# A change to a kernel

A Trainium2 kernel in Tile. Each change is traced through the code before it is run; then its result is given, and at the end why.

## The inputs

From the reference program:

~~~python
kernel_name = 'mk_gnn_resnorm_d4_gnn_r8_44db38'
~~~

The reference program's inputs, by name, type and shape:

~~~text
x: float32 [6250, 128]
src: int32 [100000]
dst: int32 [100000]
edge_attr_128: float32 [100000, 128]
edge_type_3: int32 [100000]
edge_weight: float32 [100000]
L0_gnn_u: float32 [64, 128]
L0_gnn_W0: float32 [128, 384]
L0_gnn_b0: float32 [128]
L0_gnn_W1: float32 [128, 128]
L0_gnn_b1: float32 [128]
L0_gnn_W2: float32 [128, 128]
L0_gnn_b2: float32 [128]
L0_gnn_g0: float32 [128]
L0_gnn_bt0: float32 [128]
L0_gnn_g1: float32 [128]
L0_gnn_bt1: float32 [128]
L0_gnn_g2: float32 [128]
L0_gnn_bt2: float32 [128]
L1_gnn_W: float32 [128, 128]
L1_gnn_b: float32 [128]
L2_gnn_Wmsg: float32 [3, 256, 128]
L2_gnn_bmsg: float32 [3, 128]
L2_gnn_Wupd: float32 [256, 128]
L2_gnn_bupd: float32 [128]
L2_gnn_gamma: float32 [128]
L2_gnn_beta: float32 [128]
L3_gnn_W: float32 [128, 128]
L3_gnn_b: float32 [128]
L3_gnn_gamma: float32 [128]
L3_gnn_beta: float32 [128]
~~~

## The kernel

This version passes the check below. Parts that the changes do not touch are left out, as marked.

~~~python
import math
from contextlib import ExitStack
import concourse.bass as bass
import concourse.tile as tile
from concourse import mybir
from concourse._compat import with_exitstack
from concourse.masks import make_identity
F32 = mybir.dt.float32
F16 = mybir.dt.float16
BF16 = mybir.dt.bfloat16
I32 = mybir.dt.int32
AF = mybir.ActivationFunctionType
OP = mybir.AluOpType
AX = mybir.AxisListType
N, E, D = 6250, 100000, 128
NW = 49
NP = NW * 128
NB = 13
CH = E // 128
ET = E - CH * 128
UN = 11
EPS = 1e-5
NBD, CB, NCH = 23, 34, 782
# ... lines 24 to 29 stand in the diff
TW = 640.0
SX = 1024.0
SY = 256.0
SWT = 4096.0
SA = 64.0
KGROUPS = [[0], [1, 2], [3, 4], [5]]
WB, RINGS = 4, ((8, 7, 14), (6, 6, 12))
PACE, PACEA, PSTART = 1.4, 0.08, 7
DF, SF, YB, PRE = (1.2, 0.93, 1.2), 1.0, 4, 20
BA = 6
NOSYNC = mybir.DependencyInfo(mybir.DependencyClass.NoSync, mybir.DependencyReason.DATA)
def quant(q, sg):
    q = min(max(q, 0.0), 1.0)
    return N * q * q + sg * 2.0 * N * q * math.sqrt(q * (1.0 - q) / E)
def window(c0, c1, sg=6.0, pad=3):
    lo = int(math.floor(quant(128.0 * c0 / E, -sg))) - pad
    hi = int(math.ceil(quant(128.0 * c1 / E, sg))) + pad + 1
    return max(lo, 0), min(hi, NP)
WIN = [window(c, c + 1) for c in range(NCH)]
WINB = [window(CB * b, CB * b + CB, 5.0) for b in range(NBD)]
def cols(x, k):
    return min(512, x - 512 * k)
def blocks(x):
    return (x + 511) // 512
def pairs(x, k):
    r = []
    for b in range(NBD):
        x0, x1 = max(WINB[b][0], 512 * k), min(WINB[b][1], 512 * k + 512, x)
        if x0 < x1:
            r.append((b, x0, x1))
    return r
def bands(x):
    return max(b for b in range(NBD) if WINB[b][0] < x) + 1
B1, B2, B3 = bands(X1), bands(X2), bands(X3)
def spans(ks):
    span = {}
    for k in ks:
# ... lines 67 to 85 left out
class Gnn:
    def __init__(self, ctx, tc, a, out):
        self.ctx, self.tc, self.nc, self.a, self.out = ctx, tc, tc.nc, a, out
        self.const = ctx.enter_context(tc.tile_pool(name="const", bufs=1))
        self.dram = ctx.enter_context(tc.tile_pool(name="dram", bufs=1, space=bass.MemoryType.DRAM))
    def setup(self):
        nc, tc, a = self.nc, self.tc, self.a
        c = self.const
        self.ident = c.tile([128, 128], F32, name="ident")
        make_identity(nc, self.ident)
    def load_weights(self, wt):
# ... lines 97 to 104 left out
        def brow(name, src):
            return load(name, bass.AP(tensor=src.tensor, offset=src.offset, ap=[[0, 128], [1, 128]]), [128, 128])
# ... lines 107 to 124 left out
    def prepare_weights(self, tile):
        nc, a, c, wt = self.nc, self.a, self.const, self.wt
        def tr(name, src, pool=c):
            p = tile()
            nc.tensor.transpose(p, src, self.ident)
# ... lines 130 to 144 left out
        for t in range(3):
            for k, dst in ((0, self.m2[:, t, :]), (1, self.p2[:, 1 + t, :])):
# ... lines 147 to 149 left out
                nc.scalar.copy(dst, p)
# ... lines 151 to 164 left out
        nc.vector.tensor_scalar(row[:, 0:512], lo, 2048.0, None, op0=OP.mult)
# ... lines 166 to 179 left out
    def load_x(self, pool):
        nc, a = self.nc, self.a
        self.xn = pool.tile([128, NW, 128], F32, name="xn")
        nc.vector.memset(self.xn[:, NW - 1, :], 0.0)
        nc.scalar.dma_start(self.xn[:, 0:NW - 1, :], a["x"][0:128 * (NW - 1)].rearrange("(w p) d -> p w d", p=128))
        nc.scalar.dma_start(self.xn[0:N - 128 * (NW - 1), NW - 1, :], a["x"][128 * (NW - 1):N])
    def x_block(self, wk, b, bufs=2):
        nc, a = self.nc, self.a
        k = min(4, NW - 4 * b)
        t = wk.tile([128, 4, 128], F32, name="xb", bufs=bufs)
        if b < NB - 1:
            nc.sync.dma_start(t, self.rows_ap(a["x"], b, k))
        else:
            nc.vector.memset(t[:, 0, :], 0.0)
            nc.sync.dma_start(t[0:N - 512 * b, 0, :], a["x"][512 * b:N])
        return t[:, 0:k, :]
    def transpose_block(self, ps, wk, b, bufs=2, x=None):
        nc = self.nc
        k = min(4, NW - 4 * b)
        if x is None:
            x = self.xn[:, 4 * b:4 * b + k, :]
        p = ps.tile([128, 512], F32, name="xtr", bufs=1)
        for j in range(k):
            nc.tensor.transpose(p[:, 128 * j:128 * j + 128], x[:, j, :], self.ident)
        t = wk.tile([128, 512], F32, name="xt", bufs=bufs)
        nc.scalar.copy(t[:, 0:128 * k], p[:, 0:128 * k])
        return t
    def bcast(self, p, col, b):
        for j in range(min(4, NW - 4 * b)):
            self.nc.tensor.transpose(p[:, 128 * j:128 * j + 128],
                                     col[:, 4 * b + j:4 * b + j + 1].to_broadcast([128, 128]), self.ident)
    def rsqrt(self, wk, r, v):
        nc = self.nc
        f = v.shape[1]
        t = wk.tile([128, 4, 4], F32, name="rsq", bufs=6)
        i, h, b = t[:, 0, 0:f].bitcast(I32), t[:, 1, 0:f], t[:, 2, 0:f]
        nc.vector.tensor_scalar(h, v, EPS, None, op0=OP.add)
        nc.vector.tensor_scalar(i, h.bitcast(I32), 1, None, op0=OP.arith_shift_right)
        nc.vector.tensor_scalar(r.bitcast(I32), i, -1.0, 1597463007.0, op0=OP.mult, op1=OP.add)
        for _ in range(3):
# ... lines 220 to 226 stand in the diff
        for j in range(k):
            nc.vector.bn_stats(s[:, j, :], y[:, j, :])
        for j in range(k):
            nc.vector.bn_aggr(mv[:, j, :], s[:, j, :])
        r = wk.tile([128, 4], F32, name="lnr", bufs=6)
        if table:
            nc.vector.tensor_scalar(r[:, 0:k], mv[:, 0:k, 1], EPS, None, op0=OP.add)
            nc.scalar.activation(r[:, 0:k], r[:, 0:k], AF.Sqrt)
            nc.vector.reciprocal(r[:, 0:k], r[:, 0:k])
        else:
            self.rsqrt(wk, r[:, 0:k], mv[:, 0:k, 1])
# ... lines 238 to 244 stand in the diff
                                        op0=OP.subtract, op1=OP.mult)
    def rows_ap(self, d, b, k):
        return d[512 * b:512 * b + 128 * k].rearrange("(j p) d -> p j d", p=128)
    def stats_block(self, wk, b):
        nc = self.nc
        k = min(4, NW - 4 * b)
        s = slice(4 * b, 4 * b + k)
        st, f3 = self.st[:, s], self.f3[:, s]
        nc.vector.tensor_scalar(st[:, :, 5], st[:, :, 0], 1.0, None, op0=OP.max)
        nc.vector.tensor_copy(st[:, :, 11], st[:, :, 5])
        nc.vector.tensor_scalar(st[:, :, 10], st[:, :, 5], SX, None, op0=OP.mult)
        nc.vector.reciprocal(st[:, :, 5], st[:, :, 5])
        nc.vector.tensor_mul(f3, st[:, :, 1:4], st[:, :, 5:6].to_broadcast([128, k, 3]))
        nc.vector.tensor_scalar(st[:, :, 6], st[:, :, 4], 1.0, None, op0=OP.add)
        m = wk.tile([128, 2, 4], F32, name="dm")
        nc.vector.tensor_scalar(m[:, 0, :k], st[:, :, 6], 0.0, None, op0=OP.is_gt)
        nc.vector.tensor_scalar(m[:, 1, :k], m[:, 0, :k], -1.0, 1.0, op0=OP.mult, op1=OP.add)
        nc.vector.tensor_mul(st[:, :, 6], st[:, :, 6], m[:, 0, :k])
        nc.vector.tensor_add(st[:, :, 6], st[:, :, 6], m[:, 1, :k])
        nc.scalar.activation(st[:, :, 6], st[:, :, 6], AF.Sqrt)
        nc.vector.reciprocal(st[:, :, 6], st[:, :, 6])
        nc.vector.tensor_mul(st[:, :, 6], st[:, :, 6], m[:, 0, :k])
        nc.vector.tensor_scalar(st[:, :, 8], st[:, :, 5], 1.0 / SX, None, op0=OP.mult)
        nc.vector.tensor_scalar(st[:, :, 9], st[:, :, 5], 1.0 / SY, None, op0=OP.mult)
        nc.vector.tensor_scalar(st[:, :, 7], st[:, :, 6], SX, None, op0=OP.mult)
    def self_l1(self, wk, b, acc, cd):
        nc = self.nc
        k = min(4, NW - 4 * b)
        x = self.xn[:, 4 * b:4 * b + k, :]
        for j in range(k):
            xs = wk.tile([128, 128], F32, name="n1x")
            nc.scalar.activation(xs, x[:, j, :], AF.Copy, scale=self.st[:, 4 * b + j, cd:cd + 1])
            nc.tensor.matmul(acc[:, 128 * j:128 * j + 128], xs, self.ident, start=False, stop=False,
                             skip_group_check=True)
    def node_l1(self, ps, wk, b, acc, cs):
        nc = self.nc
        k = min(4, NW - 4 * b)
        x = self.xn[:, 4 * b:4 * b + k, :]
# ... lines 283 to 288 left out
        for j in range(k):
            nc.vector.scalar_tensor_tensor(y[:, j, :], q[:, j, :], self.st[:, 4 * b + j, cs:cs + 1], self.l1b,
                                           op0=OP.mult, op1=OP.add)
        nc.vector.scalar_tensor_tensor(y[:, 0:k], y[:, 0:k], 0.0, x, op0=OP.max, op1=OP.add)
        self.ln(wk, x, y, k, act=True)
    def self_l2(self, ps, wk, b, xt):
# ... lines 295 to 297 left out
        for j in range(k):
# ... lines 299 to 302 left out
            for t in range(3):
                nc.vector.scalar_tensor_tensor(y[:, j, :], p[:, 1 + t, :], self.f3[:, 4 * b + j, t:t + 1],
                                               y[:, j, :], op0=OP.mult, op1=OP.add)
        return y
    def node_l2(self, ps, wk, b, q, sc, y):
        nc = self.nc
        k = min(4, NW - 4 * b)
        for j in range(k):
            nc.vector.scalar_tensor_tensor(y[:, j, :], q[:, j, :], self.st[:, 4 * b + j, sc:sc + 1], y[:, j, :],
                                           op0=OP.mult, op1=OP.add)
        self.ln(wk, y, y, k, act=True, table=False)
        gb = self.l2gam[:, None, :].to_broadcast([128, k, 128])
        bb = self.l2bet[:, None, :].to_broadcast([128, k, 128])
        nc.vector.tensor_mul(y[:, 0:k], y[:, 0:k], gb)
        nc.vector.tensor_add(y[:, 0:k], y[:, 0:k], bb)
        nc.scalar.activation(y[:, 0:k], y[:, 0:k], AF.Gelu)
        xb = self.xn[:, 4 * b:4 * b + k, :]
        nc.vector.scalar_tensor_tensor(y[:, 0:k], xb, 2.0, y[:, 0:k], op0=OP.mult, op1=OP.add)
        self.ln(wk, xb, y, k, act=True, table=False)
    def turn(self, ps, wk, b, agg):
        q = ps.tile([128, 4, 128], F32, name="n2q", bufs=1)
        for j in range(min(4, NW - 4 * b)):
            self.nc.tensor.transpose(q[:, j, :], agg[:, 128 * j:128 * j + 128], self.ident)
        return q
    def dinv_row(self, ps, wk, scale=1.0):
        nc = self.nc
        p = ps.tile([128, 512], F32, name="xtr", bufs=1)
        nc.tensor.transpose(p[0:NW, 0:128], self.st[:, :, 6], self.ident)
        t = wk.tile([NW, 128], F32, name="dvt", bufs=1)
        nc.scalar.activation(t, p[0:NW, 0:128], AF.Copy, scale=scale)
        nc.sync.dma_start(self.dvd.rearrange("o (w p) -> (o w) p", p=128), t)
    def store_x3(self, z, b, k, d, c):
        nc = self.nc
        for j in range(k):
            nc.scalar.activation(z[:, j, :], self.xn[:, 4 * b + j, :], AF.Copy, scale=self.st[:, 4 * b + j, c:c + 1])
        nc.sync.dma_start(self.rows_ap(d, b, k), z[:, 0:k])
    def node_l3(self, ps, wk, b, agg, h):
        nc = self.nc
        w = min(512, NP - 512 * b)
        z = wk.tile([128, 512], F32, name="n3z")
        dv = wk.tile([128, 512], F32, name="n3dv")
        nc.sync.dma_start(dv[:, :w], bass.AP(tensor=self.dvd.tensor, offset=self.dvd.offset + 512 * b, ap=[[0, 128], [1, w]]))
        nc.vector.tensor_mul(z[:, :w], agg[:, :w], dv[:, :w])
        p = ps.tile([128, 512], F32, name="n3", bufs=1)
        nc.tensor.matmul(p[:, :w], self.l3w, z[:, :w], start=True, stop=True)
# ... lines 348 to 361 stand in the diff
        tok = self.atok if act else self.tok
        k = int((PACEA if act else PACE) * self.npace[act]) + (4 if act else 26) * PSTART
        self.npace[act] += 1
        if k < len(tok):
            self.tc.add_manual_dep(i.ins, tok[k].name, NOSYNC, reason="pace")
    def check(self, wk, v, bound, op):
        nc = self.nc
        p, f = v.shape
        t = wk.tile([128, 128], F32, name="ck")
        if isinstance(bound, float):
            nc.vector.tensor_scalar(t[:p, :f], v, bound, None, op0=op)
        else:
            nc.vector.tensor_tensor(t[:p, :f], v, bound, op=op)
        self.flag(t[:p, :f])
    def flag(self, v):
        p = v.shape[0]
        self.nc.vector.tensor_reduce(self.bad[:p, self.nbad:self.nbad + 1], v, axis=AX.X, op=OP.max)
        self.nbad += 1
    def front(self, sc):
        nc, tc, a, c = self.nc, self.tc, self.a, self.fc
        ident = self.ident
        self.idh = sc.tile([128, 128], F16, name="idh")
        nc.vector.tensor_copy(self.idh, ident)
        pi = c.tile([128, 3], I32, name="pi")
        nc.gpsimd.iota(pi[:, 0:1], pattern=[[0, 1]], base=0, channel_multiplier=1)
        nc.vector.tensor_scalar(pi[:, 1:2], pi[:, 0:1], 4, None, op0=OP.arith_shift_right)
        nc.vector.tensor_scalar(pi[:, 2:3], pi[:, 0:1], 15, None, op0=OP.bitwise_and)
        pf = c.tile([128, 3], F32, name="pf")
        nc.vector.tensor_copy(pf, pi)
        nc.vector.tensor_scalar(pf[:, 1:2], pf[:, 1:2], 1.0, None, op0=OP.add)
        nc.vector.tensor_scalar(pf[:, 2:3], pf[:, 2:3], 128.0, None, op0=OP.mult)
        self.io = c.tile([128, 648], F16, name="io")
        nc.gpsimd.iota(self.io, pattern=[[1, 648]], base=0, channel_multiplier=0, allow_small_or_imprecise_dtypes=True)
        self.iop = c.tile([128, 648, 2], F16, name="iop")
        nc.vector.tensor_copy(self.iop, self.io[:, :, None].to_broadcast([128, 648, 2]))
        self.iof = c.tile([128, 176], F32, name="iof")
        nc.vector.tensor_copy(self.iof, self.io[:, 0:176])
        self.U = sc.tile([128, 128], F16, name="U")
        nc.vector.tensor_scalar(self.U, self.io[:, 0:128], pf[:, 0:1], None, op0=OP.is_gt)
        self.sel = sc.tile([128, 67], F16, name="sel")
# ... lines 402 to 409 left out
        self.wsb = sc.tile([NW, 1], F32, name="wsb")
        nc.vector.tensor_scalar(self.wsb, pf[0:NW, 0:1], float(LROW), None, op0=OP.mult)
# ... lines 412 to 417 left out
        self.ws = sc.tile([128, NCH], F16, name="ws")
        self.V = sc.tile([128, NCH // 2, 2, 2], F16, name="V")
        self.VD = sc.tile([128, B1 * CB // 2, 3, 2], F16, name="VD")
        self.spill = {n: self.dram.tile([128, NCH, k], dt, name="sp" + n) for n, k, dt in SPILL}
        k1i = sc.tile([128, 3, CB], I32, name="k1i")
        nc.gpsimd.iota(k1i, pattern=[[0, 3], [8, CB]], base=0, channel_multiplier=0)
        self.k1 = sc.tile([128, 3 * CB], F32, name="k1")
        nc.vector.tensor_scalar(self.k1, k1i.rearrange("p a b -> p (a b)"), pf[:, 1:2], None, op0=OP.add)
# ... lines 426 to 428 left out
    def front_group(self, g, wk, ps):
        nc, a = self.nc, self.a
        ident, pf = self.ident, self.pf
# ... lines 432 to 437 left out
        nc.sync.dma_start(win[:, :, 0:R], bass.AP(tensor=a["const"].tensor, offset=a["const"].offset + 3 * NCH + r0,
# ... lines 439 to 444 left out
        for dst, nm in ((t[:, 0, :], "src"), (t[:, 1, :], "dst"), (t[:, 2, :], "edge_type_3"), (wf, "edge_weight")):
            nc.sync.dma_start(dst[:full], a[nm][r0 * 128:(r0 + full) * 128].rearrange("(r p) -> r p", p=128))
            if g == 7:
                nc.sync.dma_start(dst[full:R, 0:ET], a[nm][(r0 + full) * 128:E].rearrange("(r p) -> r p", p=ET))
# ... lines 449 to 452 left out
        nc.vector.scalar_tensor_tensor(f[:R, 5], f[:R, 2], float(NP), f[:R, 0], op0=OP.mult, op1=OP.add)
        pa = ps.tile([128, 512], F32, name="fr", bufs=1)
        pb = ps.tile([128, 512], F32, name="bk", bufs=1)
        def tr(p, q, src):
            o = p[:, 102 * q:102 * q + R]
            nc.tensor.transpose(o, src, ident[:R, :R])
# ... lines 459 to 466 left out
        nc.vector.tensor_scalar(Vv[:, 1], pr(tp), pf[:, 2:3], None, op0=OP.add)
# ... lines 468 to 480 left out
        nc.scalar.activation(one["wt"][:, 0:R], pw, AF.Copy, scale=SA)
        nc.scalar.activation(sta[:, 0:R, 3], pw, AF.Copy, scale=SWT)
        nc.vector.scalar_tensor_tensor(sta[:, 0:R, 4], pw, SWT, sta[:, 0:R, 3], op0=OP.mult, op1=OP.subtract)
        for n, k, dt in SPILL:
            nc.sync.dma_start(self.spill[n][:, sl, :], o[n][:, 0:R, :])
        if nd > 0:
            Dv = self.VD.rearrange("p c v i -> p v c i")[:, :, r0 // 2:(r0 + nd) // 2, :]
            nc.vector.tensor_scalar(db[:, :nd], db[:, :nd], 0.0, TW - 1.0, op0=OP.max, op1=OP.min)
            nc.vector.scalar_tensor_tensor(Dv[:, 0], pr(ty[:, :nd]), TW, pr(db[:, :nd]), op0=OP.mult, op1=OP.add)
            nc.vector.tensor_scalar(Dv[:, 0], Dv[:, 0], 1.0, None, op0=OP.add)
            nc.scalar.copy(Dv[:, 1], pr(sta[:, 0:nd, 3]))
            nc.scalar.copy(Dv[:, 2], pr(sta[:, 0:nd, 4]))
    def sort_to(self, n, w, ps):
        while self.nsort < n:
# ... lines 495 to 498 left out
            if self.pend is not None:
# ... lines 500 to 502 left out
    def sort_front(self, b, w, ps):
# ... lines 504 to 525 left out
        nc.vector.scalar_tensor_tensor(ixf, self.base[:, b:b + 1], float(LROW - 128), self.wsb, op0=OP.min, op1=OP.add)
# ... lines 527 to 529 left out
        for q in range(4):
            k = min(5, 17 - 5 * q)
            S = ps.tile([128, 5, NW, 2], F32, name="S")
            nc.tensor.matmul(S[:, 0:k], self.U, oh[:, 5 * q:5 * q + k], start=True, stop=False, skip_group_check=True)
            for j in range(2 * k):
                nc.tensor.matmul(S[:, j // 2, :, j % 2], self.idh[0:CB, 10 * q + j:10 * q + j + 1].to_broadcast([CB, 128]), Cs, start=False,
                                 stop=(j == 2 * k - 1), skip_group_check=True)
# ... lines 537 to 543 left out
    def sort_back(self, b, w, ps, oh, sl, ix):
# ... lines 545 to 547 left out
        for h0 in range(0, CB // 2, 6):
# ... lines 549 to 554 left out
            for v in range(NV):
                src = self.V[:, :, v] if v < 2 else self.VD[:, :, v - 2]
                self.token(nc.vector.tensor_tensor(pv[:, 0:n, v], oh[:, h0:h1],
                                                   src[:, 17 * b + h0:17 * b + h1, None, :].to_broadcast([128, n, NW, 2]),
                                                   op=OP.mult))
# ... lines 560 to 564 left out
        if b < B1:
# ... lines 566 to 574 left out
            nc.vector.scalar_tensor_tensor(cl[:, 1, 0:NW], gt[:, 2], -TW, cs[:, 2], op0=OP.mult, op1=OP.add)
            if b < B2:
                nc.vector.scalar_tensor_tensor(gt[:, 2], cs[:, 2], 0.0, gt[:, 0], op0=OP.is_gt, op1=OP.subtract)
                nc.vector.tensor_sub(gt[:, 3], gt[:, 0], gt[:, 1])
                nc.vector.scalar_tensor_tensor(self.celle[:, b, 0:NW], gt[:, 3], 65536.0, gt[:, 2], op0=OP.mult, op1=OP.add)
# ... lines 580 to 582 left out
        nc.vector.tensor_scalar(L[:, 0], cs[:, 0], 0.0, float(4352 * 128 * b), op0=OP.is_gt, op1=OP.mult)
        nc.vector.scalar_tensor_tensor(L[:, 1], cs[:, 0], 2048.0, cs[:, 1], op0=OP.mult, op1=OP.add)
        self.token(nc.vector.tensor_add(L[:, 0], L[:, 0], L[:, 1]))
        lp = ce[:, 256:384]
        nc.tensor.transpose(lp[0:NW, 0:128], L[:, 0], self.ident)
        li = w.tile([NW, 128], I32, name="li")
        self.token(nc.vector.tensor_copy(li, lp[0:NW, 0:128]))
        nc.gpsimd.indirect_dma_start(out=self.lst, out_offset=bass.IndirectOffsetOnAxis(ap=ix[:, 0:1], axis=0),
                                     in_=li, in_offset=None)
    def load_level(self, r, w, ps, w48=None):
        nc = self.nc
        n = NW - 1 if w48 is None else w48
        li = w.tile([NW, 128], I32, name="lvi", bufs=3)
        if w48 is None:
# ... lines 597 to 604 left out
        nc.tensor.transpose(p[:, 0:n], lf[0:n], self.ident[0:n, 0:n])
# ... lines 606 to 610 left out
        nc.vector.tensor_scalar(f[:, 0:n], Li[:, 1, 0:n], 0.0, 1000.0, op0=OP.is_equal, op1=OP.mult)
        ei = self.eix[:, :, r] if w48 is None else self.eix[:, NW - 1, r:r + n]
        sl = self.slv[:, 0:NW - 1, r] if w48 is None else self.slv[:, NW - 1, r:r + n]
        nc.vector.tensor_add(sl, f[:, 0:n], Li[:, 2, 0:n])
        nc.vector.tensor_scalar(ei[:, 0:n], Li[:, 1, 0:n], -16.0, 0.0, op0=OP.add, op1=OP.max)
    def l0_group(self, first_group, rs, wss, w, ps, after=None):
        nc, a = self.nc, self.a
        for t0 in range(0, len(wss), 3):
# ... lines 619 to 621 left out
            for j in range(k):
                ws = wss[t0 + j]
                oh = {}
                for q in range(0, len(rs), 4):
# ... lines 626 to 633 left out
                    for i in range(n):
# ... lines 635 to 637 left out
                        nc.gpsimd.indirect_dma_start(out=g[:, 0:128], out_offset=None, in_=a["edge_attr_128"],
                                                     in_offset=bass.IndirectOffsetOnAxis(ap=self.eix[:, ws, r:r + 1], axis=0))
                        nc.tensor.matmul(acc[:, j, 0:129], o[:, i // 2, :, i % 2], g[:, 0:129], start=first, stop=(r == rs[-1]),
                                         skip_group_check=True)
# ... lines 642 to 647 left out
            if after is not None:
                after(wss[t0] + k)
    def l0(self, xs, srt, h1, wt):
        nc, tc = self.nc, self.tc
        with tc.tile_pool(name="gat", bufs=2) as w, ExitStack() as pst:
            self.accp = pst.enter_context(tc.tile_pool(name="accp", bufs=2, space=bass.MemoryType.PSUM))
            ps = srt.enter_context(tc.tile_pool(name="srp", bufs=2, space=bass.MemoryType.PSUM))
            sw = srt.enter_context(tc.tile_pool(name="srt", bufs=2, side="right"))
# ... lines 656 to 658 left out
            for rs, last in GROUPS:
# ... lines 660 to 671 left out
                if self.nsort == NBD + 1 and srt is not None:
                    srt.close()
                    srt = None
                    ps = pst.enter_context(tc.tile_pool(name="srq", bufs=2, space=bass.MemoryType.PSUM))
                    self.hl1 = h1.enter_context(tc.tile_pool(name="hl1p", bufs=1, side="right")).tile(
                        [128, NW, 2, 128], F16, name="hl1")
                    self.bw.append(xs.enter_context(tc.tile_pool(name="bx", bufs=1, side="right")))
                    mp = pst.enter_context(tc.tile_pool(name="n0a", bufs=1, space=bass.MemoryType.PSUM))
                    mw = xs.enter_context(tc.tile_pool(name="n0v", bufs=2, side="right"))
# ... lines 681 to 684 left out
                seen.add(last)
# ... lines 686 to 688 left out
    def open_l1(self, h1):
        hp = h1.enter_context(self.tc.tile_pool(name="lists", bufs=1, side="right"))
# ... lines 691 to 694 left out
    def window_checks(self, wk):
# ... lines 696 to 701 left out
        for c0 in range(0, NCH, 196):
            n = min(196, NCH - c0)
            win = wk.tile([128, 3, 196], F32, name="wn", bufs=1)
            nc.sync.dma_start(win[:, :, 0:n], bass.AP(tensor=a["const"].tensor, offset=a["const"].offset + c0,
                                                      ap=[[0, 128], [NCH, 3], [1, n]]))
            full = min(n, CH - c0)
            def inside(v, p, lo, hi, nd):
# ... lines 709 to 712 left out
                if lo is None:
# ... lines 714 to 724 left out
    def mlp_first(self, n, ps, wk):
        nc, S, h = self.nc, self.S, self.flat
        while self.nmlp < NB and n >= (min(NW, 4 * self.nmlp + 4) if self.nmlp < NB - 1 else NW - 1):
# ... lines 728 to 736 left out
            for j in range(k):
                v = wk.tile([128, 128], F32, name="ve", bufs=2)
                nc.scalar.activation(v, S[:, 4 * b + j, 0:128], AF.Copy, scale=rc[:, j:j + 1])
                nc.tensor.transpose(p[:, 128 * j:128 * j + 128], v, self.ident)
# ... lines 741 to 744 left out
        nc = self.nc
        w = min(512, NP - 512 * b)
        p = ps.tile([128, 512], F32, name="n0", bufs=1)
        nc.tensor.matmul(p[:, :w], self.w0a, xt[:, :w], start=True, stop=False)
        nc.tensor.matmul(p[:, :w], self.w0b, vt[:, :w], start=False, stop=True)
        self.mlp_relu(b, h, p, self.b0, 0)
    def mlp_relu(self, b, h, p, bias, l):
        nc = self.nc
        n0, n1 = 512 * b, min(NP, 512 * b + 512)
        nc.scalar.activation(h[:, n0:n1], p[:, 0:n1 - n0], AF.Relu, bias=bias)
        nc.vector.bn_stats(self.bns[l][:, b, :], h[:, n0:min(N, n1)])
    def bn_scale(self, wk, s, g, bt):
        nc = self.nc
        mv = wk.tile([128, 2], F32, name="bnm")
        nc.vector.bn_aggr(mv, s)
        sc = wk.tile([128, 2], F32, name="bnc")
        nc.vector.tensor_scalar(sc[:, 0:1], mv[:, 1:2], EPS, None, op0=OP.add)
        nc.scalar.activation(sc[:, 0:1], sc[:, 0:1], AF.Sqrt)
        nc.vector.reciprocal(sc[:, 0:1], sc[:, 0:1])
        nc.vector.tensor_mul(sc[:, 0:1], sc[:, 0:1], g)
        nc.vector.tensor_mul(sc[:, 1:2], mv[:, 0:1], sc[:, 0:1])
        nc.vector.tensor_sub(sc[:, 1:2], bt, sc[:, 1:2])
        return sc
    def mlp_rest(self, h, done, xsrc=None):
        nc, tc = self.nc, self.tc
        with tc.tile_pool(name="n0p", bufs=2, space=bass.MemoryType.PSUM) as ps, tc.tile_pool(name="n0w", bufs=2) as wk:
            for l in range(2):
                sc = self.bn_scale(wk, self.bns[l], self.l0g[l], self.l0t[l])
                ws = wk.tile([128, 128], F32, name="n0ws", bufs=1)
                nc.vector.tensor_scalar(ws, self.w12[l], sc[:, 0:1], None, op0=OP.mult)
                p = ps.tile([128, 512], F32, name="n0", bufs=3)
                nc.tensor.matmul(p[:, 0:1], self.w12[l], sc[:, 1:2], start=True, stop=True)
                bi = wk.tile([128, 1], F32, name="n0bi")
                nc.vector.tensor_add(bi, p[:, 0:1], self.l0b[l + 1])
                for b in range(NB):
                    w = min(512, NP - 512 * b)
                    p = ps.tile([128, 512], F32, name="n0", bufs=3)
# ... lines 782 to 807 stand in the diff
    def build(self):
        nc, tc = self.nc, self.tc
        H = WB // 2
        flip = 0
        for ks in KGROUPS:
            specs = [("t", X1, F16, self.at), ("e", X2, I32, self.ae), ("w", X3, F32, self.aw)]
            span = spans(ks)
            for w0 in range(0, NW, WB):
                wn = min(WB, NW - w0)
                w2 = (wn + 1) // 2
                wk, ps = self.bw[flip % 2 if ks[0] else 0], self.bp
                nh, ne, nw = RINGS[flip % 2 if ks[0] else 0]
                flip += 1
                def pv(x):
                    return x[:, w0:w0 + 2 * w2].rearrange("p (a i) -> p a i", i=2)
                rhs, hot, lhs = {}, {}, {}
                r, off = wk.tile([128, H, RC, 2], F16, name="br", bufs=1), 0
                for b, (x0, x1) in span.items():
                    n, l0 = x1 - x0, WINB[b][0]
                    rhs[b] = r[:, 0:w2, off:off + n]
                    off += n
                    self.pace(nc.vector.tensor_tensor(
                        rhs[b], self.iop[:, None, x0 - l0 + 1:x1 - l0 + 1, :].to_broadcast([128, w2, n, 2]),
                        pv(self.cell[:, b, 1])[:, :, None, :].to_broadcast([128, w2, n, 2]), op=OP.is_equal))
                    hot[b] = wk.tile([128, H, 128, 2], F16, name="bh", bufs=nh)
                    self.pace(nc.vector.tensor_tensor(
                        hot[b][:, 0:w2], self.iop[:, None, 0:128, :].to_broadcast([128, w2, 128, 2]),
                        pv(self.cell[:, b, 0])[:, :, None, :].to_broadcast([128, w2, 128, 2]), op=OP.is_equal))
                for nm, nb, dt, dst in specs:
                    for b in span:
                        if not any(b == q for k in ks if k < blocks(nb) for q, _, _ in pairs(nb, k)):
                            continue
                        lhs[nm, b] = []
                        for m in self.masks(nm, b):
                            l = hot[b]
                            if m is not None:
                                l = wk.tile([128, H, 128, 2], BF16 if nm == "e" else F16, name="bl" + nm,
                                            bufs=ne if nm == "e" else nw)
                                if nm == "w" and b < BA:
                                    for j in range(wn):
                                        self.pace(nc.scalar.activation(l[:, j // 2, :, j % 2], hot[b][:, j // 2, :, j % 2],
                                                                       AF.Copy, scale=m[:, w0 + j:w0 + j + 1]), True)
                                else:
                                    self.pace(nc.vector.tensor_tensor(l[:, 0:w2], hot[b][:, 0:w2],
                                                                      pv(m)[:, :, None, :].to_broadcast([128, w2, 128, 2]),
                                                                      op=OP.mult))
                            lhs[nm, b].append(l)
                    for k in ks:
# ... lines 856 to 859 left out
                        for j in range(wn):
# ... lines 861 to 865 left out
                            for i, (b, x0, x1, l) in enumerate(todo):
                                o = x0 - span[b][0]
                                nc.tensor.matmul(p[:, x0 - 512 * k:x1 - 512 * k], l[:, j // 2, :, j % 2],
                                                 rhs[b][:, j // 2, o:o + x1 - x0, j % 2], start=(i == 0),
                                                 stop=(i == len(todo) - 1), skip_group_check=True)
                            nc.scalar.activation(stage[:, j % J, 0:nco], p[:, 0:nco], AF.Copy,
                                                 scale=SA / SWT if nm == "w" else 1.0)
                            if j % J == J - 1 or j == wn - 1:
                                j0 = j - j % J
                                nc.sync.dma_start(dst[k][:, w0 + j0:w0 + j + 1, :], stage[:, 0:j + 1 - j0, 0:nco])
# ... lines 876 to 881 left out
    def stats(self, ps, wk, b):
        nc = self.nc
        sta = ps.tile([128, 512], F32, name="lsta", bufs=1)
        nc.tensor.matmul(sta, self.zero16[:, 0:128], self.zero16, start=True, stop=False, skip_group_check=True)
        cs = [c for c in range(NCH) if touch(c, b)]
        for i in range(0, len(cs), 2):
            for c, o in zip(cs[i:i + 2], self.hot2(wk, cs[i:i + 2], "o2h")):
                lo, hi = WIN[c]
                x0, x1 = max(lo, 512 * b), min(hi, 512 * b + 512)
                if x0 < x1:
                    nc.tensor.matmul(sta[0:5, x0 - 512 * b:x1 - 512 * b], self.sta[:, c, :], o[:, x0 - lo:x1 - lo],
                                     start=False, stop=False, skip_group_check=True)
            yield 1
        self.take_stats(ps, wk, b, sta)
    def hot2(self, wk, cs, name="o2"):
# ... lines 897 to 903 left out
    def layer(self, l):
        nc, tc = self.nc, self.tc
        ix = self.yix if l == 2 else self.six
        table = {1: self.t1d, 2: self.t2d, 3: self.t3d}[l]
# ... lines 908 to 911 left out
        with tc.tile_pool(name="lw", bufs=2, reuse_waits="tile") as wk, \
                tc.tile_pool(name="lp", bufs=1, space=bass.MemoryType.PSUM, reuse_waits="tile") as ps:
            if l == 3:
                h = self.hl2.rearrange("p a b c -> p (a b c)").bitcast(F32)
                ida = wk.tile([128, 128], F16, name="ida", bufs=1)
                nc.vector.tensor_scalar(ida, self.ident, SA, None, op0=OP.mult)
# ... lines 918 to 920 left out
            def bank(b):
                if b not in acc:
                    acc[b] = ps.tile([128, 512], F32, name="lacc" if tails[b] else "ld", bufs=3 if l > 1 and tails[b] else 2)
                    if tails[b] or l == 1:
                        nc.tensor.matmul(acc[b], zero[:, 0:128], zero, start=True, stop=False, skip_group_check=True)
                    if l == 3:
                        for j in range(min(4, NW - 4 * b)):
                            for p in range(2):
                                nc.tensor.matmul(acc[b][:, 128 * j:128 * j + 128], self.hl1[:, 4 * b + j, p, :], ida,
                                                 start=not tails[b] and j == 0 and p == 0, stop=False, skip_group_check=True)
# ... lines 931 to 933 left out
            def add_self(b):
                added.add(b)
                self.self_l1(wk, b, acc[b], 10)
            def all_stats():
                for b in order:
                    yield from self.stats(ps, wk, b)
                    known.add(b)
# ... lines 941 to 947 left out
            def finish(b, q=None):
# ... lines 949 to 958 left out
                else:
                    if q is None:
# ... lines 961 to 969 left out
            def dense(b):
# ... lines 971 to 976 left out
                for w0 in range(0, NW, WG):
# ... lines 978 to 985 left out
                    elif l == 1:
# ... lines 987 to 991 left out
                    for j in range(WG):
                        ws = w0 + j
                        if l == 3:
# ... lines 995 to 998 left out
                            for p, m in ((0, th), (1, th), (0, tl)):
                                nc.tensor.matmul(A[:, 0:n], self.hl1[:, ws, p, :], m[:, 0:n],
                                                 start=False, stop=False, skip_group_check=True)
                        elif l == 1:
                            for p in range(2):
                                nc.tensor.matmul(A[:, 0:n], self.hl1[:, ws, p, :], t[:, j, 0:n],
                                                 start=False, stop=False, skip_group_check=True)
# ... lines 1006 to 1012 left out
                if l == 2:
                    sv = []
                    for v in range(3):
                        sv.append(wk.tile([128, 512], F32, name="sv", bufs=3))
                        nc.scalar.activation(sv[v][:, 0:n], S[v][:, 0:n], AF.Copy, scale=SY / SX * (1.0 if v == 0 else 2.0 ** 24))
                    if tails[b]:
                        for v in range(3):
                            nc.tensor.matmul(bank(b)[:, 0:n], self.ms[:, v, :], sv[v][:, 0:n], start=False, stop=False,
                                             skip_group_check=True)
# ... lines 1022 to 1027 left out
                dfin.add(b)
# ... lines 1029 to 1033 left out
            done = 0
# ... lines 1035 to 1042 left out
            for i, c in enumerate(range(c0, NCH)):
# ... lines 1044 to 1048 left out
                nc.gpsimd.indirect_dma_start(out=g, out_offset=None, in_=table,
                                             in_offset=bass.IndirectOffsetOnAxis(ap=ix[:, c:c + 1], axis=0))
# ... lines 1051 to 1055 left out
                else:
                    o = wk.tile([128, 256], F32, name="to3", bufs=4)
                    nc.vector.tensor_scalar(o[:, 0:hi - lo], self.iof[:, 0:hi - lo], self.dl[:, c:c + 1],
                                            self.wt[:, c:c + 1], op0=OP.is_equal, op1=OP.mult)
                    parts = [g]
                for b in range(max(lo, X // 512 * 512) // 512, (hi - 1) // 512 + 1):
                    x0, x1 = max(lo, 512 * b, X), min(hi, 512 * b + 512)
                    for part in parts:
                        if x0 < x1:
                            nc.tensor.matmul(bank(b)[:, x0 - 512 * b:x1 - 512 * b], part, o[:, x0 - lo:x1 - lo],
                                             start=False, stop=False, skip_group_check=True)
                while done * nt * DF[l - 1] < (i + 1) * steps:
                    k = next(gen, None)
                    if k is None:
                        break
                    done += k
                while l == 1 and nst * nt * SF < (i + 1) * npairs and next(sgen, None) is not None:
# ... lines 1073 to 1083 left out
            if l == 1:
                self.dinv_row(ps, wk, 1.0 / (SX * SA))
# ... lines 1086 to 1088 left out
    def take_stats(self, ps, wk, b, sta):
# ... lines 1090 to 1094 left out
        for j in range(k):
            nc.tensor.transpose(p[:, j, 0:5], t[0:5, 128 * j:128 * j + 128], self.ident[0:5, 0:5])
# ... lines 1097 to 1103 left out
        nc.vector.tensor_scalar(s[:, :, 4], s[:, :, 4], 1.0 / SWT, None, op0=OP.mult)
        self.stats_block(wk, b)
    def y_block(self, ps, wk, b):
# ... lines 1107 to 1110 left out
        for j in range(k):
# ... lines 1112 to 1115 left out
            nc.scalar.activation(t[:, :, 0, :], p, AF.Copy, scale=SY)
            nc.vector.scalar_tensor_tensor(t[:, :, 1, :], p, SY, t[:, :, 0, :], op0=OP.mult, op1=OP.subtract)
            nc.sync.dma_start(self.t2d.rearrange("(t n) d -> n t d", t=3)[n0:n0 + 128],
                              t.rearrange("p t h d -> p t (h d)"))
    def fast(self):
# ... lines 1121 to 1128 left out
        with tc.tile_pool(name="fc", bufs=1) as self.fc:
# ... lines 1130 to 1132 left out
            self.xn = self.flat.rearrange("p (w d) -> p w d", d=128)
            srt = ExitStack()
            wt = srt.enter_context(tc.tile_pool(name="wtmp", bufs=1, side="right"))
            self.front(srt.enter_context(tc.tile_pool(name="sc", bufs=1, side="right")))
            h1 = ExitStack()
            xs = ExitStack()
            with tc.tile_pool(name="l0s", bufs=1) as sp, tc.tile_pool(name="bst", bufs=2) as self.bst, \
                    tc.tile_pool(name="bw", bufs=1) as bw, \
                    tc.tile_pool(name="bp", bufs=2, space=bass.MemoryType.PSUM) as self.bp:
# ... lines 1142 to 1161 left out
            with h1, tc.tile_pool(name="hp", bufs=1) as self.hp:
# ... lines 1163 to 1167 left out
                if self.stop:
                    for b in range(NB):
                        if b < NB - 1:
                            nc.sync.dma_start(self.rows_ap(self.out, b, 4), self.xn[:, 4 * b:4 * b + 4, :])
                        else:
                            nc.sync.dma_start(self.out[512 * b:N], self.xn[0:N - 512 * b, 4 * b, :])
    def guard(self):
        nc, tc = self.nc, self.tc
        with tc.tile_pool(name="gdp", bufs=1, space=bass.MemoryType.PSUM) as ps, tc.tile_pool(name="gdw", bufs=1) as wk:
# ... lines 1177 to 1199 left out
    def gen_agg(self, dst, M, seg, lhs, nper=1):
        nc, tc = self.nc, self.tc
        HB = 7
        with tc.tile_pool(name="gc", bufs=1) as gc, tc.tile_pool(name="gk", bufs=2) as gk, \
                tc.tile_pool(name="gp", bufs=1, space=bass.MemoryType.PSUM) as gp:
# ... lines 1205 to 1207 left out
            for half in range(2):
# ... lines 1209 to 1214 left out
                for b in range(nb):
                    nc.tensor.matmul(acc[:, b, :], zero[:, 0:128], zero, start=True, stop=False, skip_group_check=True)
                def body(e0, rows, per):
                    sg = gk.tile([128, UN], I32, name="gsg")
                    nc.sync.dma_start(sg[:rows, :per], seg[bass.ds(e0, rows * per)].rearrange("(p u) -> p u", u=per))
# ... lines 1220 to 1222 left out
                    for u in range(per):
# ... lines 1224 to 1226 left out
                        for b in range(nb):
                            nc.tensor.matmul(acc[:M, b, :], l, oh[:rows, 512 * b:512 * b + 512],
                                             start=False, stop=False, skip_group_check=True)
# ... lines 1230 to 1232 left out
                for b in range(nb):
                    w = min(512, NP - n0 - 512 * b)
                    nc.scalar.copy(dst[:M, n0 + 512 * b:n0 + 512 * b + w], acc[:M, b, :w])
    def lhs_rows(self, src):
        nc = self.nc
        def f(gk, e0, rows, per):
            t = gk.tile([128, UN, 128], F32, name="grow")
            nc.sync.dma_start(t[:rows, :per, :], src[bass.ds(e0, rows * per)].rearrange("(p u) d -> p u d", u=per))
# ... lines 1241 to 1249 left out
    def ld(self, gk, name, src, e0, rows, per, dt):
        t = gk.tile([128, UN], dt, name=name)
        self.nc.sync.dma_start(t[:rows, :per], src[bass.ds(e0, rows * per)].rearrange("(p u) -> p u", u=per))
# ... lines 1253 to 1267 left out
    def lhs_gather(self, table, typed=False, weighted=False):
        nc, a = self.nc, self.a
        def f(gk, e0, rows, per):
            ix = self.ld(gk, "gix", a["src"], e0, rows, per, I32)
            if typed:
# ... lines 1273 to 1277 left out
                nc.vector.scalar_tensor_tensor(ix[:rows, :per], tf[:rows, 0, :per], float(NP), tf[:rows, 1, :per],
                                               op0=OP.mult, op1=OP.add)
# ... lines 1280 to 1282 left out
            def get(u):
                nc.gpsimd.indirect_dma_start(out=t[:rows, u, :], out_offset=None, in_=table,
                                             in_offset=bass.IndirectOffsetOnAxis(ap=ix[:rows, u:u + 1], axis=0))
                if weighted:
                    nc.vector.tensor_scalar(t[:rows, u, :], t[:rows, u, :], w[:rows, u:u + 1], None, op0=OP.mult)
# ... lines 1288 to 1290 left out
    def general(self):
# ... lines 1292 to 1295 left out
        with tc.tile_pool(name="gagg", bufs=1) as ga:
            agg = ga.tile([128, NP], F32, name="agg")
            self.load_x(ga)
            self.gen_agg(agg, 5, a["dst"], self.lhs_stats())
            self.rows_to_cols(agg, 5, 0)
            with tc.tile_pool(name="gsw", bufs=2) as wk:
                for b in range(NB):
                    self.stats_block(wk, b)
                with tc.tile_pool(name="gdr", bufs=1, space=bass.MemoryType.PSUM) as ps:
# ... lines 1305 to 1312 left out
            with tc.tile_pool(name="gnh", bufs=1) as hp:
                h = hp.tile([128, NP], F32, name="h0")
                with tc.tile_pool(name="gnp", bufs=2, space=bass.MemoryType.PSUM) as ps, tc.tile_pool(name="gnw", bufs=2) as wk:
# ... lines 1316 to 1321 left out
                self.mlp_rest(h, lambda wk, b, k: nc.sync.dma_start(self.rows_ap(self.x1d, b, k), self.xn[:, 4 * b:4 * b + k, :]))
            self.gen_agg(agg, 128, a["dst"], self.lhs_gather(self.x1d))
            with tc.tile_pool(name="gnp", bufs=2, space=bass.MemoryType.PSUM) as ps, tc.tile_pool(name="gnw", bufs=2) as wk:
                for b in range(NB):
                    acc = ps.tile([128, 512], F32, name="gac")
                    nc.tensor.matmul(acc[:, 0:blk(b).shape[1]], self.ident, blk(b), start=True, stop=False, skip_group_check=True)
# ... lines 1328 to 1338 left out
            self.gen_agg(agg, 128, a["dst"], self.lhs_gather(self.y2d, typed=True))
            with tc.tile_pool(name="gnp", bufs=2, space=bass.MemoryType.PSUM) as ps, tc.tile_pool(name="gnw", bufs=2) as wk:
# ... lines 1341 to 1345 left out
            self.gen_agg(agg, 128, a["dst"], self.lhs_gather(self.x3d, weighted=True))
            with tc.tile_pool(name="gnh", bufs=1) as hp:
                h = hp.tile([128, NP], F32, name="h3")
                with tc.tile_pool(name="gnp", bufs=2, space=bass.MemoryType.PSUM) as ps, tc.tile_pool(name="gnw", bufs=2) as wk:
                    for b in range(NB):
# ... lines 1351 to 1353 left out
                        for j in range(k):
                            nc.scalar.activation(z[:, j, :], self.xn[:, 4 * b + j, :], AF.Copy,
                                                 scale=self.st[:, 4 * b + j, 6:7])
                            nc.tensor.transpose(p[:, 128 * j:128 * j + 128], z[:, j, :], self.ident)
# ... lines 1358 to 1361 left out
    def rows_to_cols(self, agg, m, c0):
        nc = self.nc
        with self.tc.tile_pool(name="rtc", bufs=2, space=bass.MemoryType.PSUM) as ps:
            for w in range(NW):
                p = ps.tile([128, 512], F32, name="rc")
                nc.tensor.transpose(p[:, 0:m], agg[0:m, 128 * w:128 * w + 128], self.ident[0:m, 0:m])
                nc.vector.tensor_copy(self.st[:, w, c0:c0 + m], p[:, 0:m])
@with_exitstack
def kernel_body(ctx: ExitStack, tc: tile.TileContext, a: dict, out: bass.AP, mode="both"):
# ... lines 1371 to 1378 left out
    if mode == "general":
        wt = ctx.enter_context(tc.tile_pool(name="wtmp", bufs=1))
        g.load_weights(wt)
        with tc.tile_pool(name="wps", bufs=2, space=bass.MemoryType.PSUM) as ps:
            g.prepare_weights(lambda: ps.tile([128, 128], F32, name="wtr"))
        g.general()
    elif mode == "both":
        with tc.If(g.guard() > 0):
            g.general()
_INS = ['x', 'src', 'dst', 'edge_attr_128', 'edge_type_3', 'edge_weight', 'L0_gnn_u', 'L0_gnn_W0', 'L0_gnn_b0',
# ... lines 1389 to 1420 left out
~~~

## The check

Each version is built for the chip and then run in the instruction-level simulator with its race detector on. The run must end, and the outputs must be finite and agree with the reference within bounds. A version can fail by a data race, a semaphore race, a deadlock, NaN or inf, wrong values, a read of memory that it has not written, or a refusal by the build. The simulator fills memory that was never written with NaN and refuses most reads of bytes that still belong to an earlier tile. Tile gives a tile its slot at its first write; tiles of one tag take their slots in the order in which the code first writes them, while other ready work may be reordered; a deadlock over slots is found when the kernel is built.

## Change 1, to the kernel above

~~~diff
--- before.py
+++ after.py
@@ -24,6 +24,7 @@
 LROW = 2304
 NG = 10
 LEAD = 3
+DV = 1
 NLEV = 17
 NST = 12
 X1, X2, X3 = 3072, 2048, 2816
@@ -220,7 +221,7 @@
             nc.vector.tensor_mul(b, r, r)
             nc.vector.scalar_tensor_tensor(b, b, -0.5, h, op0=OP.mult, op1=OP.mult)
             nc.vector.scalar_tensor_tensor(r, b, 1.5, r, op0=OP.add, op1=OP.mult)
-    def ln(self, wk, dst, y, k, act=False, table=True):
+    def ln(self, wk, dst, y, k, act=False, table=True, dve=0):
         nc = self.nc
         s = wk.tile([128, 4, 6], F32, name="lns", bufs=6)
         mv = wk.tile([128, 4, 2], F32, name="lnm", bufs=6)
@@ -238,7 +239,9 @@
         if act:
             nc.vector.scalar_tensor_tensor(mv[:, 0:k, 0], mv[:, 0:k, 0], -1.0, r[:, 0:k], op0=OP.mult, op1=OP.mult)
         for j in range(k):
-            if act:
+            if j >= k - dve:
+                nc.vector.tensor_scalar(dst[:, j, :], y[:, j, :], r[:, j:j + 1], mv[:, j, 0:1], op0=OP.mult, op1=OP.add)
+            elif act:
                 nc.scalar.activation(dst[:, j, :], y[:, j, :], AF.Identity, bias=mv[:, j, 0:1], scale=r[:, j:j + 1])
             else:
                 nc.vector.tensor_scalar(dst[:, j, :], y[:, j, :], mv[:, j, 0:1], r[:, j:j + 1],
@@ -348,14 +351,15 @@
         self.mlp_relu(b, h, p, self.l3b, 3)
     def finish_l3(self, h):
         nc, tc = self.nc, self.tc
-        with tc.tile_pool(name="f3p", bufs=2, space=bass.MemoryType.PSUM) as ps, tc.tile_pool(name="f3w", bufs=2) as wk:
+        with tc.tile_pool(name="f3p", bufs=2, space=bass.MemoryType.PSUM, reuse_waits="tile") as ps, \
+                tc.tile_pool(name="f3w", bufs=2, reuse_waits="tile") as wk:
             sc = self.bn_scale(wk, self.bns[3], self.l3g, self.l3t)
             def done(wk, b, k):
                 if b < NB - 1:
                     nc.sync.dma_start(self.rows_ap(self.out, b, k), self.xn[:, 4 * b:4 * b + k, :])
                 else:
                     nc.sync.dma_start(self.out[512 * b:N], self.xn[0:N - 512 * b, 4 * b, :])
-            self.bn_out(ps, wk, h, sc, done)
+            self.bn_out(ps, wk, h, sc, done, 7)
     def token(self, i):
         self.tok.append(i.ins)
     def pace(self, i, act=False):
@@ -782,26 +786,30 @@
                     nc.tensor.matmul(p[:, :w], ws, h[:, 512 * b:512 * b + w], start=True, stop=True)
                     self.mlp_relu(b, h, p, bi, l + 1)
             sc = self.bn_scale(wk, self.bns[2], self.l0g[2], self.l0t[2])
-            self.bn_out(ps, wk, h, sc, done, xsrc)
-    def bn_out(self, ps, wk, h, sc, done, xsrc=None):
+            self.bn_out(ps, wk, h, sc, done, 3, xsrc)
+    def bn_out(self, ps, wk, h, sc, done, nf, xsrc=None):
         nc = self.nc
         for b in range(NB):
             k = min(4, NW - 4 * b)
-            z = wk.tile([128, 512], F32, name="bnz", bufs=3)
+            z = wk.tile([128, 512], F32, name="bnz", bufs=4)
             nc.scalar.activation(z[:, 0:128 * k], h[:, 512 * b:512 * b + 128 * k], AF.Identity, bias=sc[:, 1:2], scale=sc[:, 0:1])
-            p = ps.tile([128, 4, 128], F32, name="fbp", bufs=3)
+            p = ps.tile([128, 4, 128], F32, name="fbp", bufs=nf)
+            xo = self.xn[:, 4 * b:4 * b + k, :]
+            x = xsrc(wk, b) if xsrc else xo
+            nc.tensor.matmul(p[:, 0:k, :], self.ident, x, start=True, stop=False, skip_group_check=True)
             for j in range(k):
-                nc.tensor.transpose(p[:, j, :], z[:, 128 * j:128 * j + 128], self.ident)
-            y = wk.tile([128, 4, 128], F32, name="fby", bufs=3)
-            xo = self.xn[:, 4 * b:4 * b + k, :]
-            nc.vector.tensor_add(y[:, 0:k], p[:, 0:k], xsrc(wk, b) if xsrc else xo)
-            self.ln(wk, xo, y, k, act=True)
+                nc.tensor.matmul(p[:, j, :], z[:, 128 * j:128 * j + 128], self.ident, start=False, stop=(j == k - 1),
+                                 skip_group_check=True)
+            self.ln(wk, xo, p, k, act=True, dve=DV if k == 4 else 0)
             done(wk, b, k)
     def store_hl(self, hl, d, b, k):
         nc = self.nc
         x = self.xn[:, 4 * b:4 * b + k, :]
         t = hl[:, 4 * b:4 * b + k]
-        nc.scalar.activation(t[:, :, 0, :], x, AF.Copy, scale=SX)
+        if d is not None:
+            nc.gpsimd.tensor_scalar(t[:, :, 0, :], x, SX, None, op0=OP.mult)
+        else:
+            nc.scalar.activation(t[:, :, 0, :], x, AF.Copy, scale=SX)
         nc.vector.scalar_tensor_tensor(t[:, :, 1, :], x, SX, t[:, :, 0, :], op0=OP.mult, op1=OP.subtract)
         if d is not None:
             nc.sync.dma_start(self.rows_ap(d, b, k), t.rearrange("p j h d -> p j (h d)"))
~~~

### Trace

1. The hunks in order.
- `DV = 1`: a new constant.
- `ln` gains `dve=0`.
- In `ln`, chunks with `j >= k - dve` get a VectorE `tensor_scalar` (mult, add) from `y` to `dst` in place of the ScalarE activation.
- `finish_l3`: pools `f3p` (PSUM) and `f3w` gain `reuse_waits="tile"`, and `bn_out` is called with `nf` = 7.
- `mlp_rest` calls `bn_out` with `nf` = 3.
- `bn_out`: tag `bnz` goes from 3 to 4 slots, `fbp` takes `nf` banks, and tile `fby` with its `tensor_add` is removed. The sum is now formed in PSUM by matmuls, and `ln` reads `p` directly.
- `store_hl`: the high half `t[:, :, 0, :]` is written by GpSimd when `d is not None`.

2. Arithmetic of the new `ln` branch. With `act=True`, the line above the loop turns `mv[:, j, 0]` into `-mean * r`. The new instruction gives `y * r + (-mean * r)`, the same as `Identity` with `scale=r`, `bias=mv`. Only `bn_out` passes `dve`, and always with `act=True`. For b = 0 to 11, k = 4, so j = 3 goes to VectorE. For b = 12, k = 49 − 48 = 1, `dve` = 0 and `j >= 1` is false at j = 0. Both pointer scalars are F32 tiles in SBUF, and the one tensor input from PSUM is allowed.

3. Call arguments. `self.bn_out(ps, wk, h, sc, done, 3, xsrc)` and `self.bn_out(ps, wk, h, sc, done, 7)` both match `(ps, wk, h, sc, done, nf, xsrc=None)`. Any further caller would lie in lines left out.

4. Does the PSUM group accumulate correctly? `p` is `[128, 4, 128]` F32, which is 2048 bytes a partition, one bank.
- At b = 0, `matmul(p[:, 0:k, :], self.ident, x, start=True, ...)` computes `ident.T @ x = x` over 512 columns and 128 partitions.
- The Trainium skill, "PSUM — Partial Sum Buffer", states that such a first matmul clears the written-bits of the bank and sets them on its own columns, and that later matmuls without the flag add where the bit is set.
- For j = 0 to 3, `matmul(p[:, j, :], z[:, 128*j:128*j+128], self.ident, start=False)` gives `z_j.T @ ident = z_j.T` and lands on set bits, so `p = x + z.T`, the value `fby` held before.
- At b = 6 the slot is reused (bank 6 mod 3 = 0 in `mlp_rest`), and `start=True` overwrites all 512 columns.
- At b = 12 the first matmul covers columns 0 to 127, j = 0 adds onto those, and `ln` reads only `y[:, 0, :]`.
- All matmuls use the full array, so no row tiles share the bank. No second `start=True` falls inside a group.

5. Can the product with the identity spread a non-finite pad value? A transpose moves a NaN, whereas a matmul spreads it along the contraction, since 0 × NaN is NaN.
- The first matmul contracts over partitions, which are nodes. At b = 12 the real rows number 6250 − 6144 = 106, and rows 106 to 127 are padding.
- `x_block` writes them with `memset(t[:, 0, :], 0.0)` before the DMA, and `load_x` does the same for `xn[:, NW - 1, :]`.
- In `finish_l3`, `xo` holds layer-norm results. `node_l2` ends in `self.ln(wk, xb, y, k, ...)` over all 128 partitions, with `EPS` added to the variance, so finite rows stay finite.
- `stats_block` clamps the degree with `op0=OP.max` against 1.0 and masks column 6, so pad nodes get finite scales.
- The second matmul contracts over features, so a pad column of `z` reaches only its own pad row of `p`. `mlp_relu` writes `h[:, n0:n1]` up to `NP`.
- Which function `xsrc` is on the fast path is in lines left out. The printed writers leave the pad rows finite.

6. Aliasing of `h` and `xn`. `self.xn` is a view of `self.flat`, and `mlp_first` takes `h = self.flat`. Block b of `xn` covers columns 512b to 512b + 128k, the same columns that `z` reads from `h`. The chain is `z`, then the matmuls, then `bn_stats`, then the writes to `xo`, so the read of `h` precedes the overwrite by data dependence. The read of `xo` by the first matmul likewise precedes the write in `ln`.

7. Do two engines read one bank at once? In `ln`, ScalarE reads `p[:, 0:3, :]` and VectorE reads `p[:, 3, :]`: the same bank and all four quadrants, with no data dependence between them. The same PSUM page warns that a ScalarE read against a VectorE read collides even on disjoint columns. Both reads fall within one tile, and Tile serializes any same-bank pair of two engines within a tensor. These are plain instructions outside any critical section, so that tracking covers them. The `bn_stats` reads come before the activations through `mv` and `r`.

8. Slot reuse under `reuse_waits="tile"`. At b = 7 in `finish_l3`, the `start=True` matmul takes the bank of b = 0, whose last readers are on ScalarE and VectorE. At b = 4, `z` takes the slot read by the TensorE matmuls of b = 0. What the option does is not stated. No printed line touches a tile after its release, and each tile's readers belong to its own trip, so no slot cycle forms.

9. PSUM space. In `mlp_rest`, `n0` has 3 banks and `fbp` 3, which is 6 as before. `f3p` grows from 3 to 7 banks and has no other tag, since `bn_scale` uses `wk` only. This fits when at most one other bank is live. The printed pools `lp` and `gnp` sit in their own `with` blocks. The call sites of `finish_l3` are left out, so the total cannot be formed.

10. SBUF space. `bnz` adds 2 KiB a partition and `fby` frees 3 × 2 KiB, a net fall of 4 KiB.

11. The GpSimd `tensor_scalar`.
- Its operands `self.xn` and `hl` come from SBUF pools (`hl1p` has no PSUM space), so the ban on PSUM does not apply.
- `SX` = 1024 is a power of two, so the product is exact before the conversion to F16.
- The next line forms `x * SX - t[:, :, 0, :]` from the stored high half, so a different rounding is taken up by the low half.
- `x` is written by ScalarE and VectorE in `ln`, and the high half is read by VectorE and the DMA. These are tracked tile accesses across engines.
- Successive calls read only `xn`, which GpSimd does not write, so the warning about consecutive GpSimd instructions is not met. The shared port with VectorE costs time only.
- Whether the builder takes a strided F16 output here is not printed. The skill lists PSUM as barred to this engine.

12. Weighing. No fault follows from the printed lines: the sums match, the written-bits are set before each accumulate, and the pad rows are finite. Open points are the 7 banks at build, the GpSimd instruction form, and reuse under the new option. The riskiest new access is the VectorE read of `p[:, 3, :]` beside the ScalarE reads of the same bank. It is closed by `p = ps.tile([128, 4, 128], F32, name="fbp", bufs=nf)`, which makes both reads part of one tracked tile. The version is expected to pass.

Verdict before the run: it passes the check (chance of passing: 70 in 100).

### Result

The version passed the check.

## Why change 1 passed

A near version was refused by the build:

~~~text
ValueError: I-20728 (InstTensorScalarPtr): ins[0], tensor 'fbp_20703', is in PSUM, which the Pool engine (nc.gpsimd) cannot read or write, and the compiler refuses it. Issue this instruction on nc.vector or nc.scalar, or give it a tensor in SBUF
  line 1168, in fast: self.mlp_rest(self.flat, lambda wk, b, k: self.store_hl(self.hl1, self.t1d, b, k), self.x_block)
  line 788, in mlp_rest: self.bn_out(ps, wk, h, sc, done, xsrc)
  line 802, in bn_out: self.ln(wk, xo, p, k, act=True, pool=2 if k == 4 else 0)
  line 242, in ln: nc.gpsimd.tensor_scalar(dst[:, j, :], y[:, j, :], r[:, j:j + 1], mv[:, j, 0:1], op0=OP.mult, op1=OP.add)
~~~

From that version to this one (the hunks that bear on the fault; 3 others are left out):

~~~diff
--- before.py
+++ after.py
@@ -25,4 +25,5 @@
 NG = 10
 LEAD = 3
+DV = 1
 NLEV = 17
 NST = 12
@@ -221,5 +222,5 @@
             nc.vector.scalar_tensor_tensor(b, b, -0.5, h, op0=OP.mult, op1=OP.mult)
             nc.vector.scalar_tensor_tensor(r, b, 1.5, r, op0=OP.add, op1=OP.mult)
-    def ln(self, wk, dst, y, k, act=False, table=True, pool=0):
+    def ln(self, wk, dst, y, k, act=False, table=True, dve=0):
         nc = self.nc
         s = wk.tile([128, 4, 6], F32, name="lns", bufs=6)
@@ -239,6 +240,6 @@
             nc.vector.scalar_tensor_tensor(mv[:, 0:k, 0], mv[:, 0:k, 0], -1.0, r[:, 0:k], op0=OP.mult, op1=OP.mult)
         for j in range(k):
-            if j >= k - pool:
-                nc.gpsimd.tensor_scalar(dst[:, j, :], y[:, j, :], r[:, j:j + 1], mv[:, j, 0:1], op0=OP.mult, op1=OP.add)
+            if j >= k - dve:
+                nc.vector.tensor_scalar(dst[:, j, :], y[:, j, :], r[:, j:j + 1], mv[:, j, 0:1], op0=OP.mult, op1=OP.add)
             elif act:
                 nc.scalar.activation(dst[:, j, :], y[:, j, :], AF.Identity, bias=mv[:, j, 0:1], scale=r[:, j:j + 1])
@@ -800,5 +801,5 @@
                 nc.tensor.matmul(p[:, j, :], z[:, 128 * j:128 * j + 128], self.ident, start=False, stop=(j == k - 1),
                                  skip_group_check=True)
-            self.ln(wk, xo, p, k, act=True, pool=2 if k == 4 else 0)
+            self.ln(wk, xo, p, k, act=True, dve=DV if k == 4 else 0)
             done(wk, b, k)
     def store_hl(self, hl, d, b, k):
~~~

Once `fby` is removed, `ln` receives the PSUM tile itself: `self.ln(wk, xo, p, k, ...)` with `p = ps.tile([128, 4, 128], F32, name="fbp", ...)`. In that call, every instruction in `ln` that reads `y` has a PSUM input, so its engine must be able to reach PSUM.

The near version gave the last chunks to `nc.gpsimd.tensor_scalar(dst[:, j, :], y[:, j, :], ...)`. With `pool=2` and k = 4 these are j = 2 and 3. The message names I-20728, whose `ins[0]` is 'fbp_20703', in PSUM, which the Pool engine cannot read or write.

The rule comes from the message, and the Trainium skill, "PSUM — Partial Sum Buffer", agrees: GpSimd has no access to PSUM, while VectorE and ScalarE may read it, VectorE with at most one tensor input there.

The line that keeps this version right is `nc.vector.tensor_scalar(dst[:, j, :], y[:, j, :], r[:, j:j + 1], mv[:, j, 0:1], op0=OP.mult, op1=OP.add)`. It has one PSUM input, and its pointer scalars come from `wk` in SBUF. With `DV = 1` it takes only j = 3. The one GpSimd instruction that the change adds, in `store_hl`, reads `self.xn` and writes `hl`, not `fbp`.

The price is that ScalarE and VectorE read one bank. The race detector reported no conflict. No run on the chip is shown.

The trace in hindsight. The deciding steps were 2 and 11: step 2 found the PSUM input legal on VectorE, and step 11 found that the GpSimd operands lie outside PSUM. The result settles, for the build and the simulator, the 7 banks of `f3p` (step 9), the strided F16 output on GpSimd (step 11), reuse under `reuse_waits="tile"` (step 8) and the shared bank (step 7). The traceback of the near version shows that `xsrc` on its fast path is `self.x_block`, whose `memset` step 5 cited, and that `h` is `self.flat`, as step 6 took. Steps 3, 5 and 9 rested on left-out lines, step 8 on unstated behaviour of the option, and step 11 on the unprinted allocation of `self.flat`.

To carry over. When a change removes an SBUF staging tile and hands a PSUM tile to a shared helper, check the engine of every instruction in that helper that reads the argument: GpSimd cannot read PSUM, and VectorE may take one tensor input from it.
